# A change to a kernel

A Trainium2 kernel in raw Bass. Each change is traced through the code before it is run; then its result is given, and at the end why.

## The inputs

From the reference program:

~~~python
kernel_name = 'mk_prb_d4_jaxref_r8_0ba322'
~~~

The reference program's inputs, by name, type and shape:

~~~text
L0_attn_hidden_states: float32 [2, 512, 256]
L0_attn_Wq: float32 [256, 256]
L0_attn_bq: float32 [256]
L0_attn_Wk: float32 [256, 256]
L0_attn_bk: float32 [256]
L0_attn_Wv: float32 [256, 256]
L0_attn_bv: float32 [256]
L0_attn_Wo: float32 [256, 256]
L0_attn_bo: float32 [256]
L0_attn_truth_gate: float32 [1]
L0_attn_balance_gate: float32 [1]
L0_attn_order_gate: float32 [1]
L0_attn_justice_gate: float32 [1]
L0_attn_harmony_gate: float32 [1]
L0_ffn_w_gate: float32 [1024, 256]
L0_ffn_w_up: float32 [1024, 256]
L0_ffn_w_down: float32 [256, 1024]
L1_attn_Wq: float32 [256, 256]
L1_attn_Wk: float32 [256, 256]
L1_attn_Wv: float32 [256, 256]
L1_attn_Wo: float32 [256, 256]
L1_attn_Wg1: float32 [256, 16]
L1_attn_Wg2: float32 [16, 256]
L1_attn_norm_weight: float32 [256]
L1_ffn_gate_w: float32 [256, 8]
L1_ffn_w_gate: float32 [8, 256, 176]
L1_ffn_w_up: float32 [8, 256, 176]
L1_ffn_w_down: float32 [8, 176, 256]
L1_ffn_sw_gate: float32 [256, 352]
L1_ffn_sw_up: float32 [256, 352]
L1_ffn_sw_down: float32 [352, 256]
L2_attn_wq: float32 [256, 256]
L2_attn_wk: float32 [256, 64]
L2_attn_wv: float32 [256, 64]
L2_attn_wo: float32 [256, 256]
L2_ffn_router_weight: float32 [8, 256]
L2_ffn_router_bias: float32 [8]
L2_ffn_gate_up_proj: float32 [8, 256, 512]
L2_ffn_gate_up_proj_bias: float32 [8, 512]
L2_ffn_down_proj: float32 [8, 256, 256]
L2_ffn_down_proj_bias: float32 [8, 256]
L3_attn_memory: float32 [256, 128]
L3_attn_Wq: float32 [1024, 256]
L3_attn_Wk: float32 [1024, 128]
L3_attn_Wv: float32 [1024, 128]
L3_attn_Wo: float32 [256, 1024]
L3_attn_log_beta: float32 [8]
L3_attn_g_state: float32 [256]
L3_attn_b_state: float32 [256]
L3_attn_g_mem: float32 [128]
L3_attn_b_mem: float32 [128]
L3_ffn_gate_w: float32 [16, 256]
L3_ffn_expert_gate_up: float32 [16, 352, 256]
L3_ffn_expert_down: float32 [16, 256, 176]
L3_ffn_shared_gate_up: float32 [1408, 256]
L3_ffn_shared_down: float32 [256, 704]
L3_ffn_shared_gate_vec: float32 [1, 256]
~~~

## The kernel

This version passes the check below. Parts that the changes do not touch are left out, as marked.

~~~python
from contextlib import ExitStack
import concourse.bass as bass
from concourse import mybir
F32 = mybir.dt.float32
BF16 = mybir.dt.bfloat16
ALU = mybir.AluOpType
ACT = mybir.ActivationFunctionType
AX = mybir.AxisListType
P = 128
D = 256
KD = D // P
AREA = 17800
WAREA = 6144
B, S = 2, 512
TOK = B * S
NT = TOK // P
TPS = S // P
H, HD = 16, 16
# ... lines 19 to 25 left out
TOPK = (0, 2, 2, 4)
CHUNKS = (8, 14, 16, 28)
LN_EPS = 1e-5
MASKED = -1e30
# ... lines 30 to 35 stand in the diff
    with ExitStack() as ctx:
        def sb(name, shape, dt=F32):
            return ctx.enter_context(nc.sbuf_tensor(name, shape, dt))
        area = sb("area", [P, AREA])
        taken = {0: 0, 1: 0, 3: 0}
        warea = sb("warea", [P, WAREA])
        wtaken = {0: 0, 3: 0}
        def part(layer, shape, area=area, taken=taken, AREA=AREA):
            size = 1
            for k in shape[1:]:
                size *= k
            at = taken[layer]
            taken[layer] = at + size
            assert at + size <= AREA
            names = "abcd"[:len(shape) - 1]
            return area[:, at:at + size].rearrange(f"p ({' '.join(names)}) -> p {' '.join(names)}",
                                                   **dict(zip(names, shape[1:])))
        def wpart(layer, shape):
            return part(layer, shape, warea, wtaken, WAREA)
        def sem(name):
            return ctx.enter_context(nc.semaphore(name))
        bank = [ctx.enter_context(nc.psum_tensor(f"bank{i}", [P, 512], F32)) for i in range(8)]
        ident = sb("ident", [P, P])
# ... lines 59 to 63 left out
        wqkv = [wpart(0, [P, KD, 768]), wpart(0, [P, KD, 768]), sb("wqkv2", [P, KD, 576])]
        wo = [sb(f"wo{n}", [P, KD, D]) for n in range(3)]
# ... lines 66 to 68 left out
        router = [None, sb("router1", [P, KD, 8]), sb("router2", [P, KD, 8]), sb("router3", [P, KD, NE])]
        rbias = sb("rbias", [P, 8])
        dbias = sb("dbias", [8, D])
        gu_bias = sb("gu_bias", [P, CHUNKS[2], 2])
# ... lines 73 to 78 left out
        wg1 = sb("wg1", [P, KD, HD])
# ... lines 80 to 82 left out
        xnT = sb("xnT", [P, KD, TOK])
# ... lines 84 to 90 left out
        qT = part(0, [P, B * NG, S])
        kT = part(0, [P, B * NG, S])
        v = part(0, [P, B * H + 2, TPS, VW])
        taken[1] = taken[0]
        kdT = part(0, [P, B * NG, S])
        raw = part(0, [P, B * H + 2, TPS, VW])
        ao = sb("ao", [P, NT, D])
        aoT = sb("aoT", [P, KD, TOK])
# ... lines 99 to 116 left out
        phase_done = sem("phase_done")
        loaded = [sem(f"weights{n}_loaded") for n in range(4)]
        x_loaded = sem("x_loaded")
        phases = {}
        def barrier(eng):
            n = phases[eng.engine] = phases.get(eng.engine, 0) + 1
            eng.drain().then_inc(phase_done, 1)
            eng.wait_ge(phase_done, 4 * n)
        def mm(o, l, r, start=True, stop=True):
            return nc.tensor.matmul(o, l, r, start=start, stop=stop)
        def total(n):
            pairs = CHUNKS[n] // 2
            t = {"stats_ready": 1, "rstd_ready": 1, "xn_ready": NT, "xn_T": NT, "xnT_ready": NT}
            for k in ("qk_ready", "v_ready", "qk_tok", "qk_T", "qk_copied", "v_copied", "ao_T", "aoT_ready",
                      "o_ready", "o_added"):
# ... lines 132 to 148 left out
        LS = {k: sem(k) for k in total(0)}
        AT = [{k: sum(total(m)[k] for m in range(n)) for k in total(0)} for n in range(4)]
        def vector_norm(dve, n):
# ... lines 152 to 160 left out
            for t in range(NT):
                dve.wait_ge(s["xn_T"], at["xn_T"] + t + 1)
                dve.tensor_copy(xnT[:, :, t * P:(t + 1) * P],
                                bank[t % 2][:, 0:D].rearrange("p (k t) -> p k t", k=KD)).then_inc(s["xnT_ready"], 1)
# ... lines 165 to 174 left out
        def scalar_norm(act, n):
            s, at = LS, AT[n]
            act.wait_ge(s["rstd_ready"], at["rstd_ready"] + 1)
            for t in range(NT):
                if t >= 2:
                    act.wait_ge(s["xn_T"], at["xn_T"] + t - 1)
                act.activation(xn[:, t % 2, :], x[:, t, :], ACT.Identity, bias=nmr[:, t:t + 1],
                               scale=rstd[:, t:t + 1]).then_inc(s["xn_ready"], 1)
        def tensor_norm(pe, n):
            s, at = LS, AT[n]
            for t in range(NT):
# ... lines 186 to 188 left out
                for k in range(KD):
                    last = nc.tensor.transpose(bank[t % 2][:, k * P:(k + 1) * P], xn[:, t % 2, k * P:(k + 1) * P],
                                               ident[:])
# ... lines 192 to 195 left out
        def v_of(t, first=0, count=H):
# ... lines 197 to 308 left out
        silu_tanh = sem("silu_tanh")
# ... lines 310 to 323 left out
        def tensor_out_product(pe, n, t):
            s, at = LS, AT[n]
            pe.wait_ge(s["aoT_ready"], at["aoT_ready"] + t + 1)
            if t >= 2:
                pe.wait_ge(s["o_added"], at["o_added"] + t - 1)
            for k in range(KD):
                last = mm(bank[2 + t % 2][:, 0:D], aoT[:, k, t * P:(t + 1) * P], wo[n][:, k, :], k == 0, k == KD - 1)
            last.then_inc(s["o_ready"], 1)
        def scalar_out(act, n):
            s, at = LS, AT[n]
            for t in range(NT):
                act.wait_ge(s["ao_T"], at["ao_T"] + t + 1)
                act.activation(aoT[:, :, t * P:(t + 1) * P], bank[t % 2][:, 0:D].rearrange("p (k t) -> p k t", k=KD),
                               ACT.Copy).then_inc(s["aoT_ready"], 1)
        def vector_out(dve, n):
# ... lines 339 to 342 left out
            for t in range(NT):
                dve.wait_ge(s["o_ready"], at["o_ready"] + t + 1)
                dve.tensor_tensor(x[:, t, :], x[:, t, :], bank[2 + t % 2][:, 0:D], ALU.add).then_inc(s["o_added"], 1)
# ... lines 346 to 364 left out
        AS = {k: sem(k) for k in ("qm_ready", "score_ready", "diff_ready", "bias_ready", "expP_ready",
# ... lines 366 to 377 left out
        def head_credits(eng, n, names):
            if n == 0:
                for k in names:
                    eng.drain().then_inc(AS[k], CREDIT[k])
        def tensor_heads(pe, n):
            s, at = AS, HEADS_AT[n]
            head_credits(pe, n, ("score_ready", "diff_ready", "turned"))
            def score(bg, i, u):
# ... lines 386 to 397 left out
                if n == 0:
                    pe.wait_ge(s["diff_read"], at["diff_read"] + i * U + u + 1)
                    pe.wait_ge(s["mean_read"], at["mean_read"] + i * U + u + 1)
                    mm(bank[FB + u % 2][:], q, kdT[:, bass.ds(bg, 1), :]).then_inc(s["diff_ready"], 1)
# ... lines 402 to 426 left out
            end = B * H // 2
# ... lines 428 to 440 left out
        def scalar_heads(act, n):
            s, at = AS, HEADS_AT[n]
            head_credits(act, n, ("expP_ready", "diff_read"))
            def body(bg, hp, i):
                for u in range(U):
# ... lines 446 to 456 left out
                    if n == 0:
                        act.wait_ge(s["mean_read"], at["mean_read"] + i * U + u + 3)
                        act.activation(bank[FB + u % 2][:, 0:S - 1], bank[FB + u % 2][:, 0:S - 1], ACT.Abs,
                                       accum_out=sum_diff_all[row]).then_inc(s["diff_read"], 1)
            head_loops(act, body)
        def vector_heads(dve, n):
# ... lines 463 to 515 left out
            end = B * H // 2
# ... lines 517 to 530 left out
        lnz_ready = sem("lnz_ready")
        kn_ready = sem("kn_ready")
        row_ready = sem("row_ready")
        fac_ready = sem("fac_ready")
        gate_exp = sem("gate_exp")
        gates_ready = sem("gates_ready")
        order_ready = sem("order_ready")
# ... lines 538 to 624 left out
        L1 = {k: sem(f"lin_{k}") for k in ("g1_ready", "g1_copied", "qx_ready", "qx_used", "sc_ready", "sc_masked",
                                            "own_ready", "own_read", "st_ready", "st_done", "gate_ready", "gate_th",
                                            "gate_read", "ms_ready", "ms_root")}
        def tensor_linear(pe):
# ... lines 629 to 634 left out
            for t in range(NT):
                first = t % TPS == 0
# ... lines 637 to 639 left out
                mm(bank[7][:, 0:D], g1T[:, ts], wg2[:]).then_inc(s["gate_ready"], 1)
                for g in range(NG):
# ... lines 642 to 647 left out
                    last.then_inc(s["sc_ready"], 1)
# ... lines 649 to 666 left out
        def scalar_linear(act):
            s = L1
            for c in range(2):
                act.wait_ge(s["g1_ready"], c + 1)
                act.activation(g1T[:, c * 512:(c + 1) * 512], bank[c][0:HD, :], ACT.Copy).then_inc(s["g1_copied"], 1)
# ... lines 672 to 676 left out
        def vector_linear(dve):
            s = L1
            for t in range(NT):
                first = t % TPS == 0
                ts = slice(t * P, (t + 1) * P)
                for g in range(NG):
                    if t:
                        dve.wait_ge(s["sc_ready"], (t - 1) * NG + g + 1)
# ... lines 685 to 689 left out
                for g in range(NG):
                    dve.wait_ge(s["sc_ready"], t * NG + g + 1)
# ... lines 692 to 839 left out
        def sync_ffn(sp, n, first, count):
            s, at = LS, AT[n]
            base = sum(CHUNKS[:n])
            with sp.Fori(first, first + count) as p:
                sp.wait_ge(s["guA_used"], at["guA_used"] + p + 1)
                sp.dma_start(wgu[0][:], a["gu"][bass.ds(p * 2 + base, 1), :, :].rearrange("a p n -> (a p) n")).then_inc(s["guA_loaded"], 16)
                if n:
                    sp.dma_start(sel[0][:], a[f"sel{n}"][bass.ds(p * 2, 1), :, :].rearrange("a p n -> (a p) n")).then_inc(s["guA_loaded"], 16)
                sp.wait_ge(s["guB_used"], at["guB_used"] + p + 1)
                sp.dma_start(wgu[1][:], a["gu"][bass.ds(p * 2 + base + 1, 1), :, :].rearrange("a p n -> (a p) n")).then_inc(s["guB_loaded"], 16)
                if n:
                    sp.dma_start(sel[1][:], a[f"sel{n}"][bass.ds(p * 2 + 1, 1), :, :].rearrange("a p n -> (a p) n")).then_inc(s["guB_loaded"], 16)
                sp.wait_ge(s["down_used"], at["down_used"] + p + 1)
                sp.dma_start(wd[:], a["down"][bass.ds(p * 2 + base, 2), :, :].rearrange("a p n -> p a n")).then_inc(s["down_loaded"], 16)
# ... lines 854 to 868 left out
        def tensor_gate_up(pe, n, p, u):
            s, at = LS, AT[n]
            half, c = u // 2, u % 2
            if half == 0:
                inc = 32 if n else 16
                pe.wait_ge(s["guB_loaded" if c else "guA_loaded"], at["guA_loaded"] + p * inc + inc)
            ts = slice(half * 512, half * 512 + 512)
            pe.wait_ge(s["gate_used"], at["gate_used"] + p * 4 + u + lag(n))
            for k in range(KD):
                last = mm(gate_bank(n, u)[:], wgu[c][:, k * P:(k + 1) * P], xnT[:, k, ts], k == 0, k == KD - 1)
            last.then_inc(s["gate_ready"], 1)
            pe.wait_ge(s["up_used"], at["up_used"] + p * 4 + u + lag(n))
            for k in range(KD):
                last = mm(up_bank(n, u)[:], wgu[c][:, (2 + k) * P:(3 + k) * P], xnT[:, k, ts], k == 0, k == KD - 1)
            last.then_inc(s["up_ready"], 1)
            if n:
                pe.wait_ge(s["comb_used"], at["comb_used"] + p * 4 + u + lag(n))
                mm(comb_bank(n, u)[:], sel[c][:], combT[:, ts]).then_inc(s["comb_ready"], 1)
            if half == 1:
                pe.drain().then_inc(s["guB_used" if c else "guA_used"], 1)
        def tensor_down(pe, n, p, half, q):
            s, at = LS, AT[n]
            if half == 0 and q == 0:
                pe.wait_ge(s["down_loaded"], at["down_loaded"] + p * 16 + 16)
            pe.wait_ge(s["h_ready"], at["h_ready"] + p * 4 + 2 * half + 2)
            pe.wait_ge(s["part_added"], at["part_added"] + p * 4 + 2 * half + q + lag(n))
            for r in range(2):
                t = 2 * q + r
                for c in range(2):
                    last = mm(part_bank(n, q)[:, r * D:(r + 1) * D], hT[:, 2 * half + c, t * P:(t + 1) * P], wd[:, c, :],
                              c == 0, c == 1)
            last.then_inc(s["part_ready"], 1)
            if half == 1 and q == 1:
                pe.drain().then_inc(s["down_used"], 1)
        def tensor_ffn(pe, n):
# ... lines 904 to 914 left out
            with pe.Fori(1, CHUNKS[n] // 2) as p:
# ... lines 916 to 918 left out
            down_1(CHUNKS[n] // 2 - 1)
        def scalar_unit(act, n, p, u):
            s, at = LS, AT[n]
            if n == 2:
                act.wait_ge(s["gate_clipped"], at["gate_clipped"] + p * 4 + u + 1)
                act.activation(th[:, u % 2, :], gl[:, u % 2, :], ACT.Tanh, scale=0.5 * 1.702).then_inc(s["tanh_ready"], 1)
            else:
                act.wait_ge(s["gate_ready"], at["gate_ready"] + p * 4 + u + 1)
                act.activation(th[:, u % 2, :], gate_bank(n, u)[:], ACT.Tanh, scale=0.5).then_inc(s["tanh_ready"], 1)
        def scalar_ffn(act, n):
            with act.Fori(0, CHUNKS[n] // 2) as p:
# ... lines 930 to 936 left out
        def vector_clip(dve, p, u):
            s, at = LS, AT[2]
            dve.wait_ge(s["gate_ready"], at["gate_ready"] + p * 4 + u + 1)
            dve.tensor_scalar(gl[:, u % 2, :], gate_bank(2, u)[:], gu_bias[:, bass.ds(p * 2 + u % 2, 1), 0:1], 7.0,
                              ALU.add, ALU.min).then_inc(s["gate_clipped"], 1)
            dve.drain().then_inc(s["gate_used"], 1)
        def vector_unit(dve, n, p, u):
            s, at = LS, AT[n]
            i, h = u % 2, hT[:, u, :]
            if n == 2:
                dve.wait_ge(s["up_ready"], at["up_ready"] + p * 4 + u + 1)
                dve.tensor_scalar(up[:, i, :], up_bank(n, u)[:], gu_bias[:, bass.ds(p * 2 + u % 2, 1), 1:2], 8.0,
                                  ALU.add, ALU.min).then_inc(s["up_used"], 1)
                dve.wait_ge(s["tanh_ready"], at["tanh_ready"] + p * 4 + u + 1)
                dve.scalar_tensor_tensor(gl[:, i, :], th[:, i, :], 1.0, gl[:, i, :], ALU.add, ALU.mult)
                dve.drain()
                dve.scalar_tensor_tensor(gl[:, i, :], up[:, i, :], -6.0, gl[:, i, :], ALU.max, ALU.mult)
                dve.drain()
            else:
                dve.wait_ge(s["tanh_ready"], at["tanh_ready"] + p * 4 + u + 1)
                dve.scalar_tensor_tensor(gl[:, i, :], th[:, i, :], 1.0, gate_bank(n, u)[:], ALU.add, ALU.mult
                                         ).then_inc(s["gate_used"], 1)
                dve.drain()
                dve.wait_ge(s["up_ready"], at["up_ready"] + p * 4 + u + 1)
                if n == 0:
                    dve.scalar_tensor_tensor(h, gl[:, i, :], 0.5, up_bank(n, u)[:], ALU.mult, ALU.mult
                                             ).then_inc(s["up_used"], 1)
                else:
                    dve.tensor_tensor(gl[:, i, :], gl[:, i, :], up_bank(n, u)[:], ALU.mult).then_inc(s["up_used"], 1)
                    dve.drain()
            if n:
                dve.wait_ge(s["comb_ready"], at["comb_ready"] + p * 4 + u + 1)
                dve.tensor_tensor(h, gl[:, i, :], comb_bank(n, u)[:], ALU.mult).then_inc(s["comb_used"], 1)
            dve.drain().then_inc(s["h_ready"], 1)
        def vector_add(dve, n, p, half, q):
            s, at = LS, AT[n]
            dve.wait_ge(s["part_ready"], at["part_ready"] + p * 4 + 2 * half + q + 1)
            t = half * TPS + 2 * q
            dve.tensor_tensor(x[:, t:t + 2, :], x[:, t:t + 2, :],
                              part_bank(n, q)[:].rearrange("p (t n) -> p t n", n=D), ALU.add).then_inc(s["part_added"], 1)
        def vector_ffn(dve, n):
            pairs = CHUNKS[n] // 2
            def unit(p, u, then=None):
                if n == 2 and then:
                    vector_clip(dve, *then)
                vector_unit(dve, n, p, u)
            def rest(p, after):
                unit(p, 1, (p, 2))
                unit(p, 2, (p, 3))
                for q in range(2):
                    vector_add(dve, n, p, 0, q)
                unit(p, 3, after)
            def add_1(p):
                for q in range(2):
                    vector_add(dve, n, p, 1, q)
# ... lines 992 to 997 left out
            with dve.Fori(1, pairs - 1) as p:
# ... lines 999 to 1005 left out
        bias2_ready = sem("bias2_ready")
        bias2_added = sem("bias2_added")
        def tensor_bias2(pe):
            for t in range(NT):
# ... lines 1010 to 1012 left out
                mm(bank[t % 2][:, 0:D], cf[:, (t % 4) * P:(t % 4 + 1) * P], dbias[:]).then_inc(bias2_ready, 1)
# ... lines 1014 to 1018 left out
        wq3 = wpart(3, [P, KD, H3 * HD3])
        wk3 = wpart(3, [P, H3 * HD3])
        wv3 = wpart(3, [P, H3 * HD3])
        wo3 = wpart(3, [P, H3, D])
        mem = sb("mem", [P, 2, P])
        memT = sb("memT", [P, MEM])
        aff = sb("aff", [P, 6])
        lbeta = sb("lbeta", [P, H3])
        st3 = sb("st3", [P, NT + 2, 6])
# ... lines 1028 to 1051 stand in the diff
            act.drain().then_inc(N3["norm1"], 1)
            act.activation(lbeta[:], lbeta[:], ACT.Exp)
            act.drain().then_inc(N3["beta"], 1)
            act.wait_ge(N3["rstd"], 1)
            for t in range(NT):
                act.activation(xn3[:, t, :], xn3[:, t, :], ACT.Identity, bias=nm3[:, t:t + 1], scale=rs3[:, t:t + 1]
                               ).then_inc(N3["normed"], 1)
            for m in range(2):
                act.activation(mem[:, m, :], mem[:, m, :], ACT.Identity, bias=nm3[:, NT + m:NT + m + 1],
                               scale=rs3[:, NT + m:NT + m + 1]).then_inc(N3["normed"], 1)
        def vector_norm3(dve):
            dve.wait_ge(N3["norm1"], 1)
            for t in range(NT):
                dve.bn_stats(st3[:, t, :], xn3[:, t, :])
# ... lines 1066 to 1070 left out
            dve.drain().then_inc(N3["stats"], 1)
            dve.wait_ge(N3["beta"], 1)
            dve.tensor_scalar(lbeta[:], lbeta[:], 0.5, None, ALU.mult)
            dve.drain()
            for t in range(NT):
                dve.wait_ge(N3["turned"], t + 1)
                for k in range(KD):
                    dve.tensor_scalar(aoT[:, k, t * P:(t + 1) * P], bank[t % 2][:, k * P:(k + 1) * P],
                                      aff[:, k:k + 1], aff[:, 2 + k:3 + k], ALU.mult, ALU.add)
                dve.drain().then_inc(N3["copied"], 1)
            dve.wait_ge(N3["turned"], NT + 1)
            dve.tensor_scalar(memT[:], bank[2][:, 0:MEM], aff[:, 4:5], aff[:, 5:6], ALU.mult, ALU.add)
            dve.drain().then_inc(N3["copied"], 1)
            for h in range(H3):
                dve.wait_ge(N3["kv_ready"], h + 1)
                dve.tensor_scalar(K3[:, h, :], bank[4 + h % 2][:, 0:MEM], lbeta[:, h:h + 1], None, ALU.mult
                                  ).then_inc(N3["kv_copied"], 1)
            for c in range(4):
                dve.wait_ge(N3["kv_ready"], H3 + c + 1)
                dve.tensor_copy(V3[:, c // 2, (c % 2) * 512:(c % 2 + 1) * 512], bank[4 + c % 2][:]
                                ).then_inc(N3["kv_copied"], 1)
        def pool_norm3(pool):
            pool.wait_ge(N3["stats"], 1)
# ... lines 1094 to 1100 left out
            pool.drain().then_inc(N3["rstd"], 1)
        def tensor_norm3(pe):
            for t in range(NT):
                pe.wait_ge(N3["normed"], t + 1)
                if t >= 2:
                    pe.wait_ge(N3["copied"], t - 1)
                for k in range(KD):
                    last = nc.tensor.transpose(bank[t % 2][:, k * P:(k + 1) * P], xn3[:, t, k * P:(k + 1) * P], ident[:])
                last.then_inc(N3["turned"], 1)
            pe.wait_ge(N3["normed"], NT + 2)
            for m in range(2):
                last = nc.tensor.transpose(bank[2][:, m * P:(m + 1) * P], mem[:, m, :], ident[:])
            last.then_inc(N3["turned"], 1)
            pe.wait_ge(N3["copied"], NT + 1)
            for h in range(H3):
                if h >= 2:
                    pe.wait_ge(N3["kv_copied"], h - 1)
                mm(bank[4 + h % 2][:, 0:MEM], wk3[:, h * HD3:(h + 1) * HD3], memT[:]).then_inc(N3["kv_ready"], 1)
            for c in range(4):
# ... lines 1120 to 1245 stand in the diff
             (bqkv, "bqkv"), (wo[0], "wo0"), (bo, "bo")],
            [(rope, "rope"), (wqkv[1], "wqkv1"), (wo[1], "wo1"), (router[1], "router1"), (lower, "lower"),
             (decay, "decay"), (decay_q, "decay_q"), (decay_k, "decay_k"), (lam_chunk, "lam_chunk"),
             (own_block, "own_block"), (wg1, "wg1"), (wg2, "wg2"), (norm_w, "norm_w")],
            [(causal, "causal"), (wqkv[2], "wqkv2"), (wo[2], "wo2"), (router[2], "router2"), (rbias, "rbias"),
             (dbias, "dbias"), (gu_bias, "gu_bias")],
            [(wq3, "wq3"), (wk3, "wk3"), (wv3, "wv3"), (wo3, "wo3"), (mem, "mem"), (aff, "aff"), (lbeta, "lbeta"),
             (router[3], "router3")],
        ]
        for n in range(4):
# ... lines 1256 to 1262 stand in the diff
        @block.sync
        def _(sp):
            sp.dma_start(x[:], a["x"]).then_inc(x_loaded, 16)
            for n in range(4):
                if n == 3:
                    sp.wait_ge(phase_done, 4 * 13)
                for dst, name in loads[n]:
                    src = a[name]
                    if load_broadcast(name):
                        src = src.to_broadcast([P] + list(src.shape[1:]))
                    sp.dma_start(dst[:], src).then_inc(loaded[n], 16)
                if n == 2:
                    sync_ffn(sp, 0, 0, CHUNKS[0] // 2)
                    sync_ffn(sp, 1, 0, CHUNKS[1] // 2)
            for n in range(2, 4):
                sync_ffn(sp, n, 0, CHUNKS[n] // 2)
# ... lines 1279 to 1306 stand in the diff
            for n in range(3):
                tensor_norm(pe, n)
                barrier(pe)
# ... lines 1310 to 1336 left out
            pe.wait_ge(loaded[3], LOADS[3])
            tensor_norm3(pe)
            barrier(pe)
# ... lines 1340 to 1350 stand in the diff
            scalar_gates(act)
            for n in range(3):
                scalar_norm(act, n)
# ... lines 1354 to 1377 left out
            barrier(act)
            act.wait_ge(loaded[3], LOADS[3])
            scalar_norm3(act)
# ... lines 1381 to 1390 stand in the diff
            dve.wait_ge(loaded[0], LOADS[0])
            vector_gates(dve)
            for n in range(3):
# ... lines 1394 to 1426 left out
            dve.wait_ge(loaded[3], LOADS[3])
            vector_norm3(dve)
            barrier(dve)
# ... lines 1430 to 1440 stand in the diff
            pool.wait_ge(gates_ready, 1)
            for n in range(3):
                pool_norm(pool, n)
# ... lines 1444 to 1461 left out
                barrier(pool)
            pool_norm(pool, 3)
            barrier(pool)
# ... lines 1465 to 1471 stand in the diff
    c = {"ident": np.eye(P, dtype=np.float32)}
    c["head_mask"] = (p[:, None] // HD == np.arange(GH)[None, :]).astype(np.float32)
    c["causal"] = np.where(p[None, :] > p[:, None], np.float32(MASKED), np.float32(0))
# ... lines 1475 to 1495 left out
    for n, w in ((1, 176), (2, 256), (3, 176)):
        unit = np.arange(CHUNKS[n] * P)
        owner = np.minimum(unit // w, EXPERTS[n])
        sel = np.zeros((CHUNKS[n], CR, P), np.float32)
        for part in range(3):
            sel[unit // P, part * NE + owner, unit % P] = 1
# ... lines 1502 to 1505 left out
def kernel(**inputs):
# ... lines 1507 to 1529 left out
    a["wq3"] = _rows(np, i["L3_attn_Wq"].T)
    a["wk3"], a["wv3"] = i["L3_attn_Wk"].T, i["L3_attn_Wv"].T
    a["wo3"] = _rows(np, i["L3_attn_Wo"].T)
# ... lines 1533 to 1543 left out
    gu, bias = i["L2_ffn_gate_up_proj"], i["L2_ffn_gate_up_proj_bias"]
    ffn.append((wide(gu[:, :, 0::2]), wide(gu[:, :, 1::2]), i["L2_ffn_down_proj"].reshape(-1, D),
                (bias[:, 0::2].reshape(-1), bias[:, 1::2].reshape(-1))))
# ... lines 1547 to 1551 left out
    a["gu"] = np.zeros((sum(CHUNKS), P, GUW), np.float32)
    a["down"] = np.zeros((sum(CHUNKS), P, D), np.float32)
    first = 0
    for n, (g, u, d, b) in enumerate(ffn):
        hidden, width = g.shape[1], CHUNKS[n] * P
        for at, w in ((0, g), (2 * P, u)):
            full = np.zeros((D, width), np.float32)
            full[:, :hidden] = w
            parts = full.reshape(KD, P, CHUNKS[n], P).transpose(2, 1, 0, 3).reshape(CHUNKS[n], P, D)
            a["gu"][first:first + CHUNKS[n], :, at:at + D] = parts
        if b is not None:
            a["gu_bias"] = np.stack([c.reshape(CHUNKS[n], P).T for c in b], 2)
        full = np.zeros((width, D), np.float32)
        full[:hidden] = d
        a["down"][first:first + CHUNKS[n]] = full.reshape(CHUNKS[n], P, D)
        first += CHUNKS[n]
# ... lines 1568 to 1575 left out
~~~

## The check

Each version is built for the chip and then run in the instruction-level simulator with its race detector on. The run must end, and the outputs must be finite and agree with the reference within bounds. A version can fail by a data race, a semaphore race, a deadlock, NaN or inf, wrong values, a read of memory that it has not written, or a refusal by the build. The simulator fills memory that was never written with NaN and refuses most reads of bytes that still belong to an earlier tile.

## Change 1, to the kernel above

~~~diff
--- before.py
+++ after.py
@@ -30,6 +30,7 @@
 H3, HD3 = 8, 128
 MEM = 256
 STEPS3 = 3
+PAIRS_IN = 12
 BARRIERS = 25
 NEWTON = 5
 def build(nc, a, out):
@@ -1028,24 +1029,20 @@
         mv3 = sb("mv3", [P, NT + 2, 2])
         rs3 = sb("rs3", [P, NT + 2])
         nm3 = sb("nm3", [P, NT + 2])
-        xn3 = part(3, [P, NT, D])
         K3 = part(3, [P, H3, MEM])
         V3 = part(3, [P, 2, H3 * HD3])
         xi = [part(3, [P, 512]) for i in range(2)]
-        sc3 = [part(3, [P, TPS, MEM]) for i in range(2)]
-        re3 = part(3, [P, 2, TPS, MEM])
-        w3 = [part(3, [P, TPS, MEM]) for i in range(2)]
+        sc3 = [[part(3, [P, TPS, MEM]) for i in range(2)] for g in range(2)]
+        re3 = [part(3, [P, 2, TPS, MEM]) for g in range(2)]
+        xn3 = re3[1].rearrange("p i t m -> p (i t m)").rearrange("p (t d) -> p t d", d=D)
         wT3 = [part(3, [P, 2, 512]) for i in range(2)]
         mx3 = sb("mx3", [P, 2, TPS])
-        tau = sb("tau", [P, 2, TPS])
-        s1 = sb("s1", [P, 2, TPS])
-        s2 = sb("s2", [P, 2, TPS])
-        na = sb("na", [P, 2, TPS])
-        nb = sb("nb", [P, 2, TPS])
+        tau, s1, s2, na, nb = [[sb(f"{k}{g}", [P, 2, TPS]) for g in range(2)] for k in ("tau", "s1_", "s2_", "na", "nb")]
         N3 = {k: sem(f"mem_{k}") for k in ("stats", "rstd", "normed", "turned", "copied", "kv_ready", "kv_copied",
-                                            "beta", "q_ready", "xi_ready", "xi_used", "sc_ready", "sc_max", "shifted",
-                                            "sums_ready", "tau_ready", "w_rel", "w_ready", "w_T", "wT_ready",
-                                            "o_ready", "o_added", "norm1")}
+                                            "beta", "norm1", "q_ready", "xi_ready", "filled", "taken", "rel_last",
+                                            "w_ready", "w_T", "wT_ready", "wq_ready", "vo_ready")}
+        tau_ready = [sem(f"mem_tau_ready{g}") for g in range(2)]
+        relu_ready = [sem(f"mem_relu_ready{g}") for g in range(2)]
         def scalar_norm3(act):
             for t in range(NT):
                 act.activation(xn3[:, t, :], x[:, t, :], ACT.Identity, bias=nmr[:, t:t + 1], scale=rstd[:, t:t + 1])
@@ -1120,126 +1117,282 @@
                 pe.wait_ge(N3["kv_copied"], H3 + c - 1)
                 mm(bank[4 + c % 2][:], memT[:, (c // 2) * P:(c // 2 + 1) * P], wv3[:, (c % 2) * 512:(c % 2 + 1) * 512]
                    ).then_inc(N3["kv_ready"], 1)
-        wq_s = part(3, [P, KD, HD3])
-        v3_s = part(3, [P, 2, HD3])
-        wo3_s = part(3, [P, D])
-        head3_ready = sem("mem_head_ready")
-        head3_used = sem("mem_head_used")
-        def tensor_attention3(pe, h):
-            n = N3
-            pe.wait_ge(head3_ready, h + 1)
+        USAGE = {"step00": 0, "step10": 1, "step01": 2, "step11": 3, "end0": 4, "start0": 5, "end1": 6, "start1": 7}
+        wq_s = [part(3, [P, KD, HD3]) for g in range(2)]
+        v3_s = [part(3, [P, 2, HD3]) for g in range(2)]
+        wo3_s = [part(3, [P, D]) for g in range(2)]
+        def usage(hp, what):
+            return 2 + hp * 8 + USAGE[what]
+        def weights_at(hp, g, st):
+            return hp * 6 + 2 * st + g
+        def tensor_query(pe, g, pair, us):
+            pe.wait_ge(N3["wq_ready"], pair + 1)
             for i in range(2):
-                pe.wait_ge(n["o_added"], h * 8 + 4 * i + 4)
+                pe.wait_ge(N3["taken"], us * 2 + i + 1)
                 for k in range(KD):
-                    last = mm(bank[2 * i][:], wq_s[:, k, :], aoT[:, k, i * 512:(i + 1) * 512], k == 0, k == KD - 1)
-                last.then_inc(n["q_ready"], 1)
+                    last = mm(bank[2 * i][:], wq_s[g][:, k, :], aoT[:, k, i * 512:(i + 1) * 512], k == 0, k == KD - 1)
+                last.then_inc(N3["q_ready"], 1)
+        def tensor_score(pe, g, pair, us):
+            for i in range(2):
+                pe.wait_ge(N3["xi_ready"], us * 2 + i + 1)
+                for t in range(TPS):
+                    last = mm(bank[2 * i + t // 2][:, (t % 2) * MEM:(t % 2 + 1) * MEM], xi[i][:, t * P:(t + 1) * P],
+                              K3[:, bass.ds(pair * 2 + g, 1), :])
+                last.then_inc(N3["filled"], 1)
+        def tensor_state(pe, g, us, wn):
+            for i in range(2):
+                pe.wait_ge(N3["taken"], us * 2 + i + 1)
+                pe.wait_ge(N3["w_ready"], wn * 2 + i + 1)
+                for m in range(2):
+                    for t in range(TPS):
+                        last = nc.tensor.transpose(bank[2 * i + m][:, t * P:(t + 1) * P],
+                                                   re3[g][:, i, t, m * P:(m + 1) * P], ident[:])
+                last.then_inc(N3["w_T"], 1)
+            for i in range(2):
+                pe.wait_ge(N3["wT_ready"], wn * 2 + i + 1)
+                for m in range(2):
+                    last = mm(bank[2 * i][:], v3_s[g][:, m, :], wT3[i][:, m, :], m == 0, m == 1)
+                last.then_inc(N3["q_ready"], 1)
+        def tensor_give(pe, g, us):
+            for i in range(2):
+                pe.wait_ge(N3["xi_ready"], us * 2 + i + 1)
+                for t in range(TPS):
+                    last = mm(bank[2 * i + t // 2][:, (t % 2) * D:(t % 2 + 1) * D], xi[i][:, t * P:(t + 1) * P],
+                              wo3_s[g][:])
+                last.then_inc(N3["filled"], 1)
+        def tensor_turn3(pe, hp, final=False):
             for st in range(STEPS3):
-                for i in range(2):
-                    j = st * 2 + i
-                    pe.wait_ge(n["xi_ready"], h * 8 + j + 1)
-                    for t in range(TPS):
-                        last = mm(bank[2 * i + t // 2][:, (t % 2) * MEM:(t % 2 + 1) * MEM], xi[i][:, t * P:(t + 1) * P],
-                                  K3[:, bass.ds(h, 1), :])
-                    last.then_inc(n["sc_ready"], 1)
-                for i in range(2):
-                    j = st * 2 + i
-                    pe.wait_ge(n["w_ready"], h * 6 + j + 1)
-                    for m in range(2):
-                        for t in range(TPS):
-                            last = nc.tensor.transpose(bank[2 * i + m][:, t * P:(t + 1) * P],
-                                                       w3[i][:, t, m * P:(m + 1) * P], ident[:])
-                    last.then_inc(n["w_T"], 1)
-                    pe.wait_ge(n["wT_ready"], h * 6 + j + 1)
-                    for m in range(2):
-                        last = mm(bank[2 * i][:], v3_s[:, m, :], wT3[i][:, m, :], m == 0, m == 1)
-                    last.then_inc(n["q_ready"], 1)
+                p = hp * STEPS3 + st
+                for g in range(2):
+                    us = usage(hp, f"step{g}{st}" if st < 2 else f"end{g}")
+                    if st == 0:
+                        pe.wait_ge(N3["vo_ready"], hp * 2 + g + 1)
+                    tensor_state(pe, g, us, weights_at(hp, g, st))
+                    if st < 2:
+                        tensor_score(pe, g, hp, us)
+                    else:
+                        tensor_give(pe, g, us)
+                        if not final:
+                            tensor_query(pe, g, hp + 1, us + 1)
+                            tensor_score(pe, g, hp + 1, us + 1)
+                    if g == 0:
+                        tensor_gate_up(pe, 3, p, 1)
+                        tensor_gate_up(pe, 3, p, 2)
+                        tensor_down(pe, 3, p, 0, 0)
+                tensor_down(pe, 3, p, 0, 1)
+                tensor_gate_up(pe, 3, p, 3)
+                tensor_down(pe, 3, p, 1, 0)
+                tensor_down(pe, 3, p, 1, 1)
+                tensor_gate_up(pe, 3, p + 1, 0)
+        def tensor_layer3(pe):
+            for g in range(2):
+                tensor_query(pe, g, 0, g)
+                tensor_score(pe, g, 0, g)
+            tensor_gate_up(pe, 3, 0, 0)
+            with pe.Fori(0, H3 // 2 - 1) as hp:
+                tensor_turn3(pe, hp)
+            tensor_turn3(pe, H3 // 2 - 1, final=True)
+            for p in range(PAIRS_IN, CHUNKS[3] // 2):
+                tensor_gate_up(pe, 3, p, 1)
+                tensor_gate_up(pe, 3, p, 2)
+                tensor_down(pe, 3, p, 0, 0)
+                tensor_down(pe, 3, p, 0, 1)
+                tensor_gate_up(pe, 3, p, 3)
+                if p + 1 < CHUNKS[3] // 2:
+                    tensor_gate_up(pe, 3, p + 1, 0)
+                tensor_down(pe, 3, p, 1, 0)
+                tensor_down(pe, 3, p, 1, 1)
+        def scalar_take(act, us):
             for i in range(2):
-                pe.wait_ge(n["xi_ready"], h * 8 + 6 + i + 1)
-                for t in range(TPS):
-                    if t >= 2:
-                        pe.wait_ge(n["o_added"], h * 8 + 4 * i + t + 7)
-                    last = mm(bank[2 * i + t % 2][:, 0:D], xi[i][:, t * P:(t + 1) * P], wo3_s[:])
-                    last.then_inc(n["o_ready"], 1)
-            pe.drain().then_inc(head3_used, 1)
-        def scalar_attention3(act, h):
-            n = N3
-            def take_xi(i, j):
-                act.wait_ge(n["q_ready"], h * 8 + j + 1)
-                act.activation(xi[i][:], bank[2 * i][:], ACT.Copy).then_inc(n["xi_ready"], 1)
-            for i in range(2):
-                take_xi(i, i)
-            for st in range(STEPS3):
-                for it in range(NEWTON + 1):
-                    for i in range(2):
-                        j = st * 2 + i
-                        act.wait_ge(n["tau_ready"], h * 6 * (NEWTON + 1) + st * 2 * (NEWTON + 1) + it * 2 + i + 1)
-                        for t in range(TPS):
-                            if it < NEWTON:
-                                act.activation(re3[:, i, t, :], sc3[i][:, t, :], ACT.Relu, bias=tau[:, i, t:t + 1],
-                                               accum_out=s1[:, i, t:t + 1])
-                            else:
-                                act.activation(re3[:, i, t, :], sc3[i][:, t, :], ACT.Relu, bias=tau[:, i, t:t + 1])
-                        act.drain().then_inc(n["w_rel"], 1)
-                for i in range(2):
-                    j = st * 2 + i
-                    act.wait_ge(n["w_T"], h * 6 + j + 1)
-                    for m in range(2):
-                        act.activation(wT3[i][:, m, :], bank[2 * i + m][:], ACT.Copy)
-                    act.drain().then_inc(n["wT_ready"], 1)
-                    take_xi(i, 2 + j)
-        def vector_attention3(dve, h):
-            n = N3
-            with_tau = h * 6 * (NEWTON + 1)
-            for st in range(STEPS3):
-                for i in range(2):
-                    j = st * 2 + i
-                    dve.wait_ge(n["sc_ready"], h * 6 + j + 1)
-                    for c in range(2):
-                        sc = bank[2 * i + c][:].rearrange("p (t m) -> p t m", m=MEM)
-                        dve.tensor_reduce(mx3[:, i, 2 * c:2 * c + 2], sc, AX.X, ALU.max)
-                    dve.memset(tau[:, i, :], 1.0)
-                    dve.drain()
-                    for c in range(2):
-                        sc = bank[2 * i + c][:].rearrange("p (t m) -> p t m", m=MEM)
-                        dve.tensor_tensor(sc3[i][:, 2 * c:2 * c + 2, :], sc,
-                                          mx3[:, i, 2 * c:2 * c + 2].unsqueeze(2).to_broadcast([P, 2, MEM]), ALU.subtract)
-                    dve.drain().then_inc(n["tau_ready"], 1)
-                for it in range(NEWTON):
-                    for i in range(2):
-                        r = with_tau + st * 2 * (NEWTON + 1) + it * 2 + i + 1
-                        dve.wait_ge(n["w_rel"], r)
-                        for t in range(TPS):
-                            dve.tensor_tensor_reduce(w3[i][:, t, :], re3[:, i, t, :], re3[:, i, t, :], 1.0, 0.0, ALU.mult, ALU.add,
-                                                     s2[:, i, t:t + 1])
-                        dve.drain()
-                        dve.scalar_tensor_tensor(nb[:, i, :], s2[:, i, :], 3.0, s1[:, i, :], ALU.add, ALU.mult)
-                        dve.tensor_tensor(na[:, i, :], s2[:, i, :], s2[:, i, :], ALU.mult)
-                        dve.drain()
-                        dve.reciprocal(nb[:, i, :], nb[:, i, :])
-                        dve.drain()
-                        dve.scalar_tensor_tensor(na[:, i, :], na[:, i, :], -1.0, nb[:, i, :], ALU.add, ALU.mult)
-                        dve.drain()
-                        dve.tensor_tensor(tau[:, i, :], tau[:, i, :], na[:, i, :], ALU.subtract)
-                        dve.drain()
-                        dve.tensor_scalar(tau[:, i, :], tau[:, i, :], MEM ** -0.5, 1.0, ALU.max, ALU.min)
-                        dve.drain().then_inc(n["tau_ready"], 1)
-                for i in range(2):
-                    r = with_tau + st * 2 * (NEWTON + 1) + NEWTON * 2 + i + 1
-                    dve.wait_ge(n["w_rel"], r)
-                    dve.tensor_tensor(w3[i][:], re3[:, i, :, :], re3[:, i, :, :], ALU.mult)
-                    dve.drain().then_inc(n["w_ready"], 1)
+                act.wait_ge(N3["q_ready"], us * 2 + i + 1)
+                act.activation(xi[i][:], bank[2 * i][:], ACT.Copy).then_inc(N3["xi_ready"], 1)
+        def scalar_newton(act, g, step, it):
+            act.wait_ge(tau_ready[g], step * (NEWTON + 1) + it + 1)
             for i in range(2):
                 for t in range(TPS):
-                    dve.wait_ge(n["o_ready"], h * 8 + 4 * i + t + 1)
-                    dve.tensor_tensor(x[:, i * TPS + t, :], x[:, i * TPS + t, :], bank[2 * i + t % 2][:, 0:D], ALU.add)
-                    dve.drain().then_inc(n["o_added"], 1)
-        def pool_attention3(pool):
-            with pool.Fori(0, H3) as h:
-                pool.wait_ge(head3_used, h + 1)
-                pool.tensor_copy(wq_s[:], wq3[:, :, bass.ds(h * HD3, HD3)])
-                pool.tensor_copy(v3_s[:], V3[:, :, bass.ds(h * HD3, HD3)])
-                pool.tensor_copy(wo3_s[:], wo3[:, bass.ds(h, 1), :])
-                pool.drain().then_inc(head3_ready, 1)
+                    last = act.activation(re3[g][:, i, t, :], sc3[g][i][:, t, :], ACT.Relu, bias=tau[g][:, i, t:t + 1],
+                                          accum_out=s1[g][:, i, t:t + 1])
+                last.then_inc(relu_ready[g], 1)
+        def scalar_last(act, g, step, wn):
+            act.wait_ge(tau_ready[g], step * (NEWTON + 1) + NEWTON + 1)
+            for i in range(2):
+                for t in range(TPS):
+                    last = act.activation(re3[g][:, i, t, :], sc3[g][i][:, t, :], ACT.Relu, bias=tau[g][:, i, t:t + 1])
+                last.then_inc(N3["rel_last"], 1)
+        def scalar_copy_weights(act, wn):
+            for i in range(2):
+                act.wait_ge(N3["w_T"], wn * 2 + i + 1)
+                act.activation(wT3[i][:, 0, :], bank[2 * i][:], ACT.Copy)
+                act.activation(wT3[i][:, 1, :], bank[2 * i + 1][:], ACT.Copy).then_inc(N3["wT_ready"], 1)
+        def scalar_turn3(act, hp, final=False):
+            for st in range(STEPS3):
+                p = step = hp * STEPS3 + st
+                more = st < 2 or not final
+                us = [usage(hp, f"step{g}{st}" if st < 2 else f"end{g}") for g in range(2)]
+                scalar_last(act, 0, step, weights_at(hp, 0, st))
+                scalar_unit(act, 3, p, 0)
+                scalar_newton(act, 1, step, 2)
+                scalar_copy_weights(act, weights_at(hp, 0, st))
+                scalar_take(act, us[0])
+                scalar_newton(act, 1, step, 3)
+                if st == 2 and more:
+                    scalar_take(act, us[0] + 1)
+                scalar_newton(act, 1, step, 4)
+                scalar_unit(act, 3, p, 1)
+                if more:
+                    scalar_newton(act, 0, step + 1, 0)
+                scalar_last(act, 1, step, weights_at(hp, 1, st))
+                if more:
+                    scalar_newton(act, 0, step + 1, 1)
+                scalar_unit(act, 3, p, 2)
+                scalar_copy_weights(act, weights_at(hp, 1, st))
+                scalar_take(act, us[1])
+                if more:
+                    scalar_newton(act, 0, step + 1, 2)
+                    if st == 2:
+                        scalar_take(act, us[1] + 1)
+                    scalar_newton(act, 0, step + 1, 3)
+                scalar_unit(act, 3, p, 3)
+                if more:
+                    scalar_newton(act, 1, step + 1, 0)
+                    scalar_newton(act, 0, step + 1, 4)
+                    scalar_newton(act, 1, step + 1, 1)
+        def scalar_layer3(act):
+            scalar_take(act, 0)
+            scalar_newton(act, 0, 0, 0)
+            scalar_take(act, 1)
+            for g, it in ((0, 1), (0, 2), (0, 3), (1, 0), (0, 4), (1, 1)):
+                scalar_newton(act, g, 0, it)
+            with act.Fori(0, H3 // 2 - 1) as hp:
+                scalar_turn3(act, hp)
+            scalar_turn3(act, H3 // 2 - 1, final=True)
+            with act.Fori(PAIRS_IN, CHUNKS[3] // 2) as p:
+                for u in range(4):
+                    scalar_unit(act, 3, p, u)
+        def vector_scores(dve, g, us):
+            for i in range(2):
+                dve.wait_ge(N3["filled"], us * 2 + i + 1)
+                sc = [bank[2 * i + c][:].rearrange("p (t m) -> p t m", m=MEM) for c in range(2)]
+                for c in range(2):
+                    dve.tensor_reduce(mx3[:, i, 2 * c:2 * c + 2], sc[c], AX.X, ALU.max)
+                dve.drain()
+                for c in range(2):
+                    last = dve.tensor_tensor(sc3[g][i][:, 2 * c:2 * c + 2, :], sc[c],
+                                             mx3[:, i, 2 * c:2 * c + 2].unsqueeze(2).to_broadcast([P, 2, MEM]),
+                                             ALU.subtract)
+                last.then_inc(N3["taken"], 1)
+            dve.memset(tau[g][:], 1.0).then_inc(tau_ready[g], 1)
+        def vector_newton(dve, g, step, it):
+            for i in range(2):
+                dve.wait_ge(relu_ready[g], step * 2 * NEWTON + it * 2 + i + 1)
+                for t in range(TPS):
+                    dve.tensor_tensor_reduce(re3[g][:, i, t, :], re3[g][:, i, t, :], re3[g][:, i, t, :], 1.0, 0.0,
+                                             ALU.mult, ALU.add, s2[g][:, i, t:t + 1])
+            dve.drain()
+            dve.scalar_tensor_tensor(nb[g][:], s2[g][:], 3.0, s1[g][:], ALU.add, ALU.mult)
+            dve.tensor_tensor(na[g][:], s2[g][:], s2[g][:], ALU.mult)
+            dve.drain()
+            dve.reciprocal(nb[g][:], nb[g][:])
+            dve.drain()
+            dve.scalar_tensor_tensor(na[g][:], na[g][:], -1.0, nb[g][:], ALU.add, ALU.mult)
+            dve.drain()
+            dve.tensor_tensor(tau[g][:], tau[g][:], na[g][:], ALU.subtract).then_inc(tau_ready[g], 1)
+        def vector_output3(dve, us):
+            dve.drain()
+            for i in range(2):
+                dve.wait_ge(N3["filled"], us * 2 + i + 1)
+                for c in range(2):
+                    t = i * TPS + 2 * c
+                    last = dve.tensor_tensor(x[:, t:t + 2, :], x[:, t:t + 2, :],
+                                             bank[2 * i + c][:].rearrange("p (t n) -> p t n", n=D), ALU.add)
+                last.then_inc(N3["taken"], 1)
+            dve.drain()
+        def vector_turn3(dve, hp, final=False):
+            for st in range(STEPS3):
+                p = step = hp * STEPS3 + st
+                more = st < 2 or not final
+                def after(g):
+                    us = usage(hp, f"step{g}{st}" if st < 2 else f"end{g}")
+                    if st == 2:
+                        vector_output3(dve, us)
+                    return us + (st == 2)
+                vector_newton(dve, 1, step, 2)
+                vector_unit(dve, 3, p, 0)
+                vector_newton(dve, 1, step, 3)
+                us = after(0)
+                if more:
+                    vector_scores(dve, 0, us)
+                vector_newton(dve, 1, step, 4)
+                vector_unit(dve, 3, p, 1)
+                if more:
+                    vector_newton(dve, 0, step + 1, 0)
+                    vector_newton(dve, 0, step + 1, 1)
+                vector_unit(dve, 3, p, 2)
+                vector_add(dve, 3, p, 0, 0)
+                us = after(1)
+                if more:
+                    vector_newton(dve, 0, step + 1, 2)
+                    vector_scores(dve, 1, us)
+                vector_add(dve, 3, p, 0, 1)
+                if more:
+                    vector_newton(dve, 0, step + 1, 3)
+                vector_unit(dve, 3, p, 3)
+                if more:
+                    vector_newton(dve, 1, step + 1, 0)
+                    vector_newton(dve, 0, step + 1, 4)
+                vector_add(dve, 3, p, 1, 0)
+                if more:
+                    vector_newton(dve, 1, step + 1, 1)
+                vector_add(dve, 3, p, 1, 1)
+        def vector_layer3(dve):
+            dve.drain().then_inc(N3["taken"], 2)
+            vector_scores(dve, 0, 0)
+            vector_newton(dve, 0, 0, 0)
+            vector_scores(dve, 1, 1)
+            for g, it in ((0, 1), (0, 2), (0, 3), (1, 0), (0, 4), (1, 1)):
+                vector_newton(dve, g, 0, it)
+            with dve.Fori(0, H3 // 2 - 1) as hp:
+                vector_turn3(dve, hp)
+            vector_turn3(dve, H3 // 2 - 1, final=True)
+            for p in range(PAIRS_IN, CHUNKS[3] // 2):
+                for u in range(3):
+                    vector_unit(dve, 3, p, u)
+                vector_add(dve, 3, p, 0, 0)
+                vector_add(dve, 3, p, 0, 1)
+                vector_unit(dve, 3, p, 3)
+                vector_add(dve, 3, p, 1, 0)
+                vector_add(dve, 3, p, 1, 1)
+        def pool_square(pool, g, wn):
+            for i in range(2):
+                pool.wait_ge(N3["rel_last"], wn * 2 + i + 1)
+                pool.tensor_tensor(re3[g][:, i, :, :], re3[g][:, i, :, :], re3[g][:, i, :, :], ALU.mult
+                                   ).then_inc(N3["w_ready"], 1)
+        def pool_query_weights(pool, pair):
+            for g in range(2):
+                pool.tensor_copy(wq_s[g][:], wq3[:, :, bass.ds((pair * 2 + g) * HD3, HD3)])
+            pool.drain().then_inc(N3["wq_ready"], 1)
+        def pool_value_weights(pool, pair, g):
+            pool.tensor_copy(v3_s[g][:], V3[:, :, bass.ds((pair * 2 + g) * HD3, HD3)])
+            pool.tensor_copy(wo3_s[g][:], wo3[:, bass.ds(pair * 2 + g, 1), :].rearrange("p a d -> p (a d)"))
+            pool.drain().then_inc(N3["vo_ready"], 1)
+        def pool_turn3(pool, hp, final=False):
+            for st in range(STEPS3):
+                for g in range(2):
+                    pool_square(pool, g, weights_at(hp, g, st))
+                    if st == 0 and g == 1 and not final:
+                        pool.wait_ge(N3["filled"], usage(hp, "step00") * 2)
+                        pool_query_weights(pool, hp + 1)
+            if not final:
+                for g in range(2):
+                    pool.wait_ge(N3["filled"], usage(hp, f"end{g}") * 2 + 2)
+                    pool_value_weights(pool, hp + 1, g)
+        def pool_layer3(pool):
+            pool_query_weights(pool, 0)
+            for g in range(2):
+                pool_value_weights(pool, 0, g)
+            with pool.Fori(0, H3 // 2 - 1) as hp:
+                pool_turn3(pool, hp)
+            pool_turn3(pool, H3 // 2 - 1, final=True)
         LOADS = [0, 0, 0, 0]
         loads = [
             [(ident, "ident"), (head_mask, "head_mask"), (gates, "gates"), (order_pos, "order_pos"), (wqkv[0], "wqkv0"),
@@ -1256,7 +1409,6 @@
             LOADS[n] = 16 * len(loads[n])
         LN_S = 6.238324625039508
         out_stored = sem("out_stored")
-        PAIRS_IN = 8
         def load_broadcast(name):
             return a[name].shape[0] == 1
         block = ctx.enter_context(nc.Block())
@@ -1279,28 +1431,6 @@
             sp.wait_ge(phase_done, 4 * BARRIERS)
             sp.dma_start(out, x[:]).then_inc(out_stored, 16)
             sp.wait_ge(out_stored, 16)
-        def tensor_ffn_pair(pe, n, p):
-            for u in range(3):
-                tensor_gate_up(pe, n, p, u)
-            tensor_down(pe, n, p, 0, 0)
-            tensor_down(pe, n, p, 0, 1)
-            tensor_gate_up(pe, n, p, 3)
-            tensor_down(pe, n, p, 1, 0)
-            tensor_down(pe, n, p, 1, 1)
-        def scalar_ffn_pair(act, n, p):
-            for u in range(4):
-                scalar_unit(act, n, p, u)
-        def vector_ffn_pair(dve, n, p):
-            for u in range(3):
-                vector_unit(dve, n, p, u)
-            vector_add(dve, n, p, 0, 0)
-            vector_add(dve, n, p, 0, 1)
-            vector_unit(dve, n, p, 3)
-            vector_add(dve, n, p, 1, 0)
-            vector_add(dve, n, p, 1, 1)
-        def ffn_loop(eng, pair, n, first=0, count=None):
-            with eng.Fori(first, first + (count or CHUNKS[n] // 2 - first)) as p:
-                pair(eng, n, p)
         @block.tensor
         def _(pe):
             pe.wait_ge(loaded[0], LOADS[0])
@@ -1340,11 +1470,7 @@
             tensor_route(pe, 3)
             barrier(pe)
             tensor_ffn_start(pe, 3)
-            pe.drain().then_inc(head3_used, 1)
-            with pe.Fori(0, H3) as h:
-                tensor_attention3(pe, h)
-                tensor_ffn_pair(pe, 3, h)
-            ffn_loop(pe, tensor_ffn_pair, 3, PAIRS_IN)
+            tensor_layer3(pe)
             barrier(pe)
         @block.scalar
         def _(act):
@@ -1381,10 +1507,7 @@
             barrier(act)
             scalar_route(act, 3)
             barrier(act)
-            with act.Fori(0, H3) as h:
-                scalar_attention3(act, h)
-                scalar_ffn_pair(act, 3, h)
-            ffn_loop(act, scalar_ffn_pair, 3, PAIRS_IN)
+            scalar_layer3(act)
             barrier(act)
         @block.vector
         def _(dve):
@@ -1430,11 +1553,7 @@
             vector_route(dve, 3)
             barrier(dve)
             vector_ffn_start(dve, 3)
-            dve.drain().then_inc(N3["o_added"], 8)
-            with dve.Fori(0, H3) as h:
-                vector_attention3(dve, h)
-                vector_ffn_pair(dve, 3, h)
-            ffn_loop(dve, vector_ffn_pair, 3, PAIRS_IN)
+            vector_layer3(dve)
             barrier(dve)
         @block.gpsimd
         def _(pool):
@@ -1465,7 +1584,7 @@
             pool_norm3(pool)
             barrier(pool)
             barrier(pool)
-            pool_attention3(pool)
+            pool_layer3(pool)
             barrier(pool)
 def _constants(np):
     p = np.arange(P)
~~~

### Trace

1. The diff, hunk by hunk.
 - `PAIRS_IN = 12` moves to the top. It was 8, near the block.
 - Layer 3 buffers: `sc3`, `re3`, `tau`, `s1`, `s2`, `na`, `nb` are doubled per head `g`, `w3` goes, and `xn3` becomes a view of `re3[1]`.
 - Semaphores: `filled`, `taken`, `rel_last`, `wq_ready`, `vo_ready`, `tau_ready[g]`, `relu_ready[g]` replace `sc_ready`, `o_added`, `w_rel` and others.
 - Attention is rewritten as two heads per turn: `USAGE`, `tensor_turn3`, `scalar_turn3`, `vector_turn3`, `pool_turn3`, on banks 0 to 3, with FFN pairs interleaved.
 - The helpers `*_ffn_pair` and `ffn_loop` go, and the four engine bodies call `*_layer3`.

2. Space. Layer 3 printed parts were 2048 (xn3) + 2048 + 2048 + 1024 + 2048 + 2048 + 2048 + 2048 + 768 = 16128 floats. They are now K3 2048, V3 2048, xi 1024, sc3 4096, re3 4096, wT3 2048, and slices 1536, which makes 16896, below `AREA = 17800`. The small tensors grow by 5 × 8 floats. Semaphores drop from 25 to 23. Nothing printed overflows.

3. `xn3` over `re3[1]`: 2·4·256 = 2048 = 8·256, so the view fits. `scalar_norm3` writes it before `tensor_norm3` transposes it. The next write to `re3[1]` is a Relu in `scalar_newton(act, 1, 0, 0)`, which comes after the barriers that follow the norm. Closed by those `barrier` calls.

4. Newton counters. Per step, `vector_scores` adds 1 to `tau_ready[g]` and five `vector_newton` calls add 5, so 6 in all. `scalar_newton` waits for `step * 6 + it + 1` and `scalar_last` for `step * 6 + 6`. For step 0 these are 1..5 and 6; for step 11, 67..71 and 72. `relu_ready[g]` gains 10 per step, which matches `step * 2 * NEWTON + it * 2 + i + 1`. These agree.

5. Can `sc3[g]` or `tau[g]` be rewritten while ScalarE still reads them? The rewrite in `vector_scores` waits on `filled`. That follows the state transposes, which wait on `w_ready`, which follows `rel_last`, raised after the last Relu. The chain holds. Pool squares `re3` in place lane by lane on the same partitions, after `rel_last`.

6. Shared `wT3[i]` and `xi[i]`: the copy for head 1 waits on `w_T` from a transpose issued after head 0's value matmuls. The Trainium skill states that matmuls start and complete in program order, so those reads are finished. For `v3_s` and `wo3_s`, Pool waits for `filled` at `usage(hp, "end{g}") * 2 + 2`, which follows the give matmuls. `wq_s` is rewritten after `filled` reaches `usage(hp, "step00") * 2`, hence after both earlier queries.

7. Bank counters at the start. `vector_layer3` adds 2 to `taken`. Usage 0 waits for `taken` ≥ 1 and 2, already met. Each usage adds 2 to `q_ready`, `xi_ready`, `filled` and `taken`. Entering usage us, half i waits for `taken` ≥ 2·us + i + 1, meaning that half i of usage us − 1 has been drained. `tensor_layer3` runs usages 0 and 1. Turn hp = 0 then has step00 = 2, step10 = 3, step01 = 4, step11 = 5, end0 = 6, start0 = 7, end1 = 8, start1 = 9. `tensor_turn3` follows that order, and with `if not final` true it runs `tensor_query` and `tensor_score` at `us + 1` after each give. The next turn starts at 10. The numbering is gapless for a looped turn.

8. Middle turn hp = 1: base 10, usages 10 to 17. Turn hp = 2: usages 18 to 25. On exit, `taken` is 2 + 2·26 = 54 once all are drained.

9. Last turn, hp = 3, `final=True`: base 2 + 24 = 26. Steps take 26, 27, 28, 29, and end0 is 30. `tensor_state(pe, 0, 30, …)` waits for `taken` ≥ 61, 62; usage 29 supplies up to 2 + 60 = 62. `tensor_give` raises `filled` to 62, and `vector_output3(dve, 30)` waits for 61 and 62, then brings `taken` to 64.

10. Does the final turn renumber end1? `usage` returns `2 + hp * 8 + USAGE[what]`, and `USAGE["end1"]` is 6 whether or not start0 ran. So end1 is 32, while start0 = 31 is skipped: `if not final:` guards its query and score, and `if more:` guards its `vector_scores` and its `scalar_take`. PE reaches `pe.wait_ge(N3["taken"], us * 2 + i + 1)` with us = 32: it needs 65, and `taken` is 64.

11. Can anything raise `taken` from 64? Its only increments are in `vector_layer3` (the first 2), `vector_scores` and `vector_output3`. On VectorE `more` is false at st = 2, so no `vector_scores` remains. The sole later one is `vector_output3(dve, 32)`, which waits for `filled` ≥ 65. `filled` is 62 and rises only by PE, which is stuck. ScalarE likewise reaches `scalar_take(act, 32)`, which needs `q_ready` ≥ 65 where only 62 were made. No increment closes the cycle.

12. The remaining FFN places: `tensor_gate_up(pe, 3, p + 1, 0)` at p = 11 asks for pair 12 of 14, and the tail guards `p + 1 < CHUNKS[3] // 2`. `hT` halves are rewritten only after the `vector_add` that waited for their `part_ready`. The definitions of `gate_bank` and `lag` are left out, so their credits are not judged.

13. Weighing. The buffers and the looped turns trace without an unordered access. The last turn's end1 waits for a skipped usage on every schedule: `taken` stops at 64 against 65. The run should stop there with PE, VectorE and ScalarE waiting on one another, so the forecast is a deadlock.

Verdict before the run: it deadlocks (chance of passing: 3 in 100).

### Result

The version deadlocked.

~~~text
DeadlockException: Deadlock detected!
simulate(): machine quiescent with 16 timeline(s) still parked — deadlock:
  core 0 I-3396: parked on SemWait { wait: SyncWait { sync_type: semaphore, id: 191, ant_name: Some("mem_taken"), wait_mode: sem_ge_imm, wait_value: Some(65), wait_reg: None }, receive_overhead_ns: 12 }
  core 0 I-5262: parked on SemWait { wait: SyncWait { sync_type: semaphore, id: 194, ant_name: Some("mem_w_T"), wait_mode: sem_ge_imm, wait_value: Some(47), wait_reg: None }, receive_overhead_ns: 8 }
  core 0 I-9356: parked on SemWait { wait: SyncWait { sync_type: semaphore, id: 190, ant_name: Some("mem_filled"), wait_mode: sem_ge_imm, wait_value: Some(65), wait_reg: None }, receive_overhead_ns: 7 }
[cut]
~~~

## Why change 1 failed

Another version passed the same check. Against the failing version:

~~~diff
--- before.py
+++ after.py
@@ -1121,8 +1121,8 @@
         wq_s = [part(3, [P, KD, HD3]) for g in range(2)]
         v3_s = [part(3, [P, 2, HD3]) for g in range(2)]
         wo3_s = [part(3, [P, D]) for g in range(2)]
-        def usage(hp, what):
-            return 2 + hp * 8 + USAGE[what]
+        def usage(hp, what, final=False):
+            return 2 + hp * 8 + USAGE[what] - (final and what == "end1")
         def weights_at(hp, g, st):
             return hp * 6 + 2 * st + g
         def tensor_query(pe, g, pair, us):
@@ -1164,7 +1164,7 @@
             for st in range(STEPS3):
                 p = hp * STEPS3 + st
                 for g in range(2):
-                    us = usage(hp, f"step{g}{st}" if st < 2 else f"end{g}")
+                    us = usage(hp, f"step{g}{st}" if st < 2 else f"end{g}", final)
                     if st == 0:
                         pe.wait_ge(N3["vo_ready"], hp * 2 + g + 1)
                     tensor_state(pe, g, us, weights_at(hp, g, st))
@@ -1228,7 +1228,7 @@
             for st in range(STEPS3):
                 p = step = hp * STEPS3 + st
                 more = st < 2 or not final
-                us = [usage(hp, f"step{g}{st}" if st < 2 else f"end{g}") for g in range(2)]
+                us = [usage(hp, f"step{g}{st}" if st < 2 else f"end{g}", final) for g in range(2)]
                 scalar_last(act, 0, step, weights_at(hp, 0, st))
                 scalar_unit(act, 3, p, 0)
                 scalar_newton(act, 1, step, 2)
@@ -1312,7 +1312,7 @@
                 p = step = hp * STEPS3 + st
                 more = st < 2 or not final
                 def after(g):
-                    us = usage(hp, f"step{g}{st}" if st < 2 else f"end{g}")
+                    us = usage(hp, f"step{g}{st}" if st < 2 else f"end{g}", final)
                     if st == 2:
                         vector_output3(dve, us)
                     return us + (st == 2)
~~~

The rule comes from the code: each usage of banks 0 to 3 adds 2 to `taken`, and usage `us` waits for `us * 2 + i + 1`, so the numbers must have no gaps.

In the last turn (hp = 3, base 26) end0 is 30. `if not final:` and `more` skip start0 on PE, ScalarE and VectorE, but `USAGE["end1"]` is 6 all the same, so end1 is 32. After end0, `taken` is 2 + 2 · 31 = 64. `tensor_state` for end1 waits for 65, the value printed for `mem_taken`. The only increment left is in `vector_output3(dve, 32)`, which waits for `filled` at 65, as printed, and PE has brought it to 62. ScalarE waits in `scalar_copy_weights` for weights number 23, which needs `w_T` at 47, as printed; the stuck PE has not issued those transposes.

The repair subtracts 1 for end1 when `final`, and passes `final` in the PE, ScalarE and VectorE turns. End1 becomes 31 and waits for 63 and 64, which end0 supplies. This is a cure: the waits still order each bank. A chip would hang as well, since no instruction left can raise the semaphore; a chip run of it is not run.

The trace in hindsight. Steps 9 and 10 decided it, with `taken` at 64 against the 65 that end1 needs; the message prints that wait.

Step 11 is false in "ScalarE likewise reaches `scalar_take(act, 32)`". `scalar_copy_weights` stands before that call, and the message parks an instruction on `mem_w_T` at 47, which is 23 · 2 + 1. The `q_ready` count of 62 is right, but that wait is not reached. The VectorE half of the step is confirmed by `mem_filled` at 65.

Step 12 left the credits of `gate_bank` and `lag` open, as left out; the pass of the other version shows no fault there in the simulator. No second fault was named.

To carry over. Where waits are computed from a hand-numbered sequence of buffer uses, recount the peeled last turn: a use skipped under a flag must also leave the numbering of the uses after it, unless its increments are supplied all the same.
